# Ordering of the sync engine's weight loads at the start of the expert FFN stage

A Trainium2 kernel in raw Bass, reviewed for correctness before it was run.

## The reference

~~~python
import numpy as np
import jax
import jax.numpy as jnp
def _softmax(x, axis=-1):
    return jax.nn.softmax(x, axis=axis)
def _gelu(x):
    return jax.nn.gelu(x, approximate=True)
def _silu(x):
    return jax.nn.silu(x)
def _sigmoid(x):
    return jax.nn.sigmoid(x)
def _layernorm(x, axis=-1, eps=1e-05):
    m = jnp.mean(x, axis=axis, keepdims=True)
    v = jnp.var(x, axis=axis, keepdims=True)
    return (x - m) / jnp.sqrt(v + eps)
def _scatter_add(tgt, idx, src, axis=0):
    return tgt.at[idx].add(src)
def _segment_sum(src, seg, n):
    return jax.ops.segment_sum(src, seg, n)
kernel_name = 'mk_prb_d1_jaxref_r4_fb2474'
def setup_inputs(seed: int=0):
    np.random.seed(seed)
    _w = jnp.asarray
    def _L0_attn_setup():
        import jax, jax.numpy as jnp
        import numpy as np
        B, S, E = (2, 512, 256)
        H, D = (16, 64)
        def _attention(q, k, v):
            dtype = q.dtype
            logits = jnp.einsum('bqhd,bkhd->bhqk', q.astype(jnp.float32), k.astype(jnp.float32))
            logits = logits / jnp.sqrt(jnp.float32(q.shape[-1]))
            mask = jnp.tril(jnp.ones((q.shape[1], q.shape[1]), dtype=jnp.bool_))
            neg = jnp.asarray(-0.7 * jnp.finfo(logits.dtype).max, dtype=logits.dtype)
            logits = jnp.where(mask, logits, neg)
            probs = jax.nn.softmax(logits, axis=-1).astype(dtype)
            return jnp.einsum('bhqk,bkhd->bqhd', probs, v)
        key = jax.random.key(seed)
        k1, k2, k3 = jax.random.split(key, 3)
        x = jax.random.normal(k1, (B, S, E), dtype=jnp.float32)
        w_qkv = jax.random.normal(k2, (E, H, 3 * D), dtype=jnp.float32) * 0.01
        w_out = jax.random.normal(k3, (H, D, E), dtype=jnp.float32) * 0.01
        return {'x': x, 'w_qkv': w_qkv, 'w_out': w_out}
    _L0_attn_in = _L0_attn_setup()
    def _L0_ffn_setup():
        import jax, jax.numpy as jnp
        import numpy as np
        E = 8
        K = 2
        CAP_FACTOR = 1.0
        key = jax.random.key(seed)
        k0, k1, k2, k3 = jax.random.split(key, 4)
        B, S, M, H = (4, 512, 256, 1024)
        x = jax.random.normal(k0, (B, S, M), jnp.float32)
        wg = jax.random.normal(k1, (M, E), jnp.float32) * 0.02
        w1 = jax.random.normal(k2, (E, M, H), jnp.float32) * 0.02
        b1 = jnp.zeros((E, H), jnp.float32)
        w2 = jax.random.normal(k3, (E, H, M), jnp.float32) * 0.02
        b2 = jnp.zeros((E, M), jnp.float32)
        return {'x': x, 'wg': wg, 'w1': w1, 'b1': b1, 'w2': w2, 'b2': b2}
    _L0_ffn_in = _L0_ffn_setup()
    _d = {'L0_attn_x': _L0_attn_in['x'], 'L0_attn_w_qkv': _L0_attn_in['w_qkv'], 'L0_attn_w_out': _L0_attn_in['w_out'], 'L0_ffn_wg': _L0_ffn_in['wg'], 'L0_ffn_w1': _L0_ffn_in['w1'], 'L0_ffn_b1': _L0_ffn_in['b1'], 'L0_ffn_w2': _L0_ffn_in['w2'], 'L0_ffn_b2': _L0_ffn_in['b2']}
    _x0 = _d['L0_attn_x']
    _d['L0_attn_x'] = jax.random.normal(jax.random.fold_in(jax.random.key(seed), 1), (8, 1024, 256), dtype=_x0.dtype)
    del _x0
    return _d
def reference(L0_attn_x, L0_attn_w_qkv, L0_attn_w_out, L0_ffn_wg, L0_ffn_w1, L0_ffn_b1, L0_ffn_w2, L0_ffn_b2):
    def _L0_attn_ref(x, w_qkv, w_out):
        import jax, jax.numpy as jnp
        import numpy as np
        B, S, E = (2, 512, 256)
        H, D = (16, 64)
        def _attention(q, k, v):
            dtype = q.dtype
            logits = jnp.einsum('bqhd,bkhd->bhqk', q.astype(jnp.float32), k.astype(jnp.float32))
            logits = logits / jnp.sqrt(jnp.float32(q.shape[-1]))
            mask = jnp.tril(jnp.ones((q.shape[1], q.shape[1]), dtype=jnp.bool_))
            neg = jnp.asarray(-0.7 * jnp.finfo(logits.dtype).max, dtype=logits.dtype)
            logits = jnp.where(mask, logits, neg)
            probs = jax.nn.softmax(logits, axis=-1).astype(dtype)
            return jnp.einsum('bhqk,bkhd->bqhd', probs, v)
        qkv = jnp.einsum('bse,ehd->bshd', x, w_qkv)
        q, k, v = jnp.split(qkv, 3, axis=-1)
        out = _attention(q, k, v)
        return jnp.einsum('bshd,hde->bse', out, w_out)
    def _L0_ffn_ref(x, wg, w1, b1, w2, b2):
        import jax, jax.numpy as jnp
        import numpy as np
        E = 8
        K = 2
        CAP_FACTOR = 1.0
        B, S, M = x.shape
        N = B * S
        capacity = int(CAP_FACTOR * K * N // E)
        xt = x.reshape(N, M)
        logits = xt @ wg
        scores = jax.nn.softmax(logits, axis=-1)
        topv, topi = jax.lax.top_k(scores, K)
        topv = topv / jnp.sum(topv, axis=-1, keepdims=True)
        masks = jax.nn.one_hot(topi.T, E, dtype=jnp.int32)
        flat = masks.reshape(K * N, E)
        locs = jnp.cumsum(flat, axis=0) - 1
        pos = jnp.sum(locs * flat, axis=-1).reshape(K, N).T
        valid = pos < capacity
        gate = topv * valid.astype(topv.dtype)
        pos_c = jnp.where(valid, pos, 0)
        xk = xt[:, None, :] * valid[..., None].astype(xt.dtype)
        disp = jnp.zeros((E, capacity, M), xt.dtype)
        disp = disp.at[topi, pos_c].add(xk)
        h = jax.nn.relu(jnp.einsum('ecm,emh->ech', disp, w1) + b1[:, None, :])
        y = jnp.einsum('ech,ehm->ecm', h, w2) + b2[:, None, :]
        out = jnp.sum(gate[..., None] * y[topi, pos_c], axis=1)
        return out.reshape(B, S, M)
    x = L0_attn_x
    xn = _layernorm(x, axis=-1)
    x = x + _L0_attn_ref(xn, L0_attn_w_qkv, L0_attn_w_out) + _L0_ffn_ref(xn, L0_ffn_wg, L0_ffn_w1, L0_ffn_b1, L0_ffn_w2, L0_ffn_b2)
    return x
_drawn_inputs = setup_inputs
def setup_inputs(seed=0):
    import zlib
    import numpy as np
    out = dict(_drawn_inputs(seed))
    spreads = {'L0_ffn_b1': (0.0, 0.308), 'L0_ffn_b2': (0.0, 0.1)}
    factors = {'L0_attn_w_qkv': 8.0, 'L0_attn_w_out': 8.0}
    for name, (base, spread) in spreads.items():
        noise = np.random.default_rng([zlib.crc32(name.encode()), seed]).standard_normal(out[name].shape)
        drawn = base * np.exp(spread * noise) if base else spread * noise
        out[name] = jnp.asarray(drawn.astype(out[name].dtype))
    for name, factor in factors.items():
        out[name] = (out[name] * factor).astype(out[name].dtype)
    return out
~~~

## The kernel before

This version failed with a semaphore race:

~~~text
SemaphoreRace: SP (I-1377) increments semaphore 113:s_wload from 48 to 64 and is not ordered after PE (I-2533)'s wait for it >= 48, which can be met by SP (I-953) (incremented it to 16), SP (I-954) (incremented it to 32), SP (I-1371) (incremented it to 48) and also by SP (I-954) (incremented it to 32), SP (I-1371) (incremented it to 48) and this update: on hardware the wait may pass after either.
~~~

Parts that the change does not touch are left out, as marked.

~~~python
from contextlib import ExitStack
import numpy as np
import concourse.bass as bass
from concourse import mybir
F32, F32R, BF16 = mybir.dt.float32, mybir.dt.float32r, mybir.dt.bfloat16
U32 = mybir.dt.uint32
ALU, ACT, AX = mybir.AluOpType, mybir.ActivationFunctionType, mybir.AxisListType
P = 128
BATCH, SEQ, MODEL = 8, 1024, 256
TOKENS = BATCH * SEQ
TILES = TOKENS // P
MC = MODEL // P
HEADS, HDIM = 16, 64
PAIRS = HEADS // 2
QT = SEQ // P
EXPERTS, TOPK, HIDDEN = 8, 2, 1024
CAP = TOPK * TOKENS // EXPERTS
SLOTS = EXPERTS * CAP
HC = HIDDEN // P
EPS = 1e-5
QSCALE = HDIM ** -0.5
MASKED = -0.7 * 3.3895314e38
class Count:
    def __init__(self, sem, per, start=0):
        self.sem, self.per, self.start = sem, per, start
    def at(self, n, k):
        return n * self.per + (self.start + k)
def apart(eng, sem):
    eng.sem_inc(sem, 1)
def constants(nc, ctx):
    t = {}
    for name, dt in (("ident", F32), ("below", BF16), ("ones", BF16)):
        t[name] = ctx.enter_context(nc.sbuf_tensor(name, [P, P], dt))
    with ExitStack() as tmp:
        s_set, s_done = (tmp.enter_context(nc.semaphore(n)) for n in ("s_const_set", "s_const"))
# ... lines 36 to 47 left out
def layernorm_and_router(nc, k, x, wg, xn_dram, logits):
    UT, RING = 4, 4
    UNITS = TILES // UT
    ROUNDS = UNITS // RING
    CU = RING // 2
    CT = CU * UT
    COLS = P // UT
    xv = x.rearrange("b s m -> (b s) m").rearrange("(u t p) m -> u p t m", t=UT, p=P)
    xnv = xn_dram.rearrange("(u t p) m -> u p t m", t=UT, p=P)
    with ExitStack() as c:
        sb = lambda n, s, d=F32: c.enter_context(nc.sbuf_tensor(n, s, d))
        ps = lambda n, s: c.enter_context(nc.psum_tensor(n, s, F32))
        sem = lambda n: c.enter_context(nc.semaphore(n))
# ... lines 61 to 74 left out
        pG = two(lambda i: ps(f"pG_{i}", [P, UT, COLS]))
        s_wg, s_wz, s_eps, s_apart = sem("s_wg"), sem("s_wz"), sem("s_eps"), sem("s_apart_ln")
        in_ = [Count(sem(f"s_in{i}"), 16) for i in range(RING)]
        out_ = [Count(sem(f"s_out{i}"), 16, 16) for i in range(RING)]
# ... lines 79 to 91 left out
        DVE_TILES, POOL_TILES = range(UT - 1), range(UT - 1, UT)
# ... lines 93 to 105 left out
        def _(e):
# ... lines 107 to 113 left out
            def body(i, first, last):
                for q in range(RING):
                    u = i * RING + q
                    e.wait_ge(norm.sem, norm.at(u, 1))
                    apart(e, s_apart)
                    e.wait_ge(normp.sem, normp.at(u, 1))
                    apart(e, s_apart)
                    if not last:
                        e.dma_start(x4[q][:], xv[bass.ds(u + RING, 1)].rearrange("u p t m -> (u p) t m")).then_inc(in_[q].sem, 16)
# ... lines 123 to 127 left out
        def _(e):
            e.memset(eps[:], EPS).then_inc(s_eps, 1)
            e.memset(wg_sb[:], 0.0).then_inc(s_wz, 1)
            def aggregate(u, q):
                h, at = q // CU, q % CU * UT
                e.wait_ge(stat.sem, stat.at(u, 1))
                apart(e, s_apart)
                for t in range(at, at + UT):
                    ins = e.bn_aggr(mv[h][:, t, :], stats[h][:, t, :])
# ... lines 137 to 174 left out
        def _(e):
            def body(i, first, last):
                for q in range(RING):
                    u = i * RING + q
                    e.wait_ge(refine.sem, refine.at(2 * i + q // CU, 5))
                    apart(e, s_apart)
                    if not first:
                        e.wait_ge(out_[q].sem, out_[q].at(i - 1, 16))
                        apart(e, s_apart)
                        e.wait_ge(tr.sem, tr.at(u - RING, 1))
                        apart(e, s_apart)
                    normalise(e, q, POOL_TILES, normp)
            rounds(e, body, False)
        @block.scalar
        def _(e):
# ... lines 190 to 196 left out
            def keep(u, b):
                e.wait_ge(gt.sem, gt.at(u, 1))
                apart(e, s_apart)
                e.activation(logits[:, bass.ds(u * UT, UT), :], pG[b][:, :, 0:EXPERTS], ACT.Copy).then_inc(gtc.sem, 1)
            def body(i, first, last):
# ... lines 202 to 257 left out
def route(nc, k, logits, pick, slot_token, prefetch, biases):
    E = EXPERTS
    SLOT_TILES = SLOTS // P
    with ExitStack() as c:
        sb = lambda n, s, d=F32: c.enter_context(nc.sbuf_tensor(n, s, d))
        sem = lambda n: c.enter_context(nc.semaphore(n))
# ... lines 264 to 275 left out
        GT = 2
        GROUPS, MARKS, RING = TILES // GT, GT * TOPK, 4
# ... lines 278 to 283 left out
        pD, pN = (c.enter_context(nc.psum_tensor(n, [P, TOPK, E, TILES], F32)) for n in ("pD", "pN"))
        pS = c.enter_context(nc.psum_tensor("pS", [P, SLOT_TILES], F32))
        s_iota, s_chain, s_exp, s_hot, s_cnt, s_max = (
            sem(n) for n in ("s_iota", "s_chain", "s_exp", "s_hot", "s_cnt", "s_max"))
        s_apart = two(lambda i: sem(f"s_apart_route{i}"))
        low_ = Count(sem("s_low"), 1)
        high_ = Count(sem("s_high"), 1)
# ... lines 291 to 305 left out
        def _(e):
# ... lines 307 to 339 left out
            for j in range(TOPK):
                ins = e.tensor_tensor(rank[:, j], rank[:, j], hot[:, j].rearrange("p t e -> p e t"), ALU.mult)
            chain(ins)
            chain(e.tensor_reduce(pos[:], rank[:].rearrange("p j e t -> p j t e"), AX.X, ALU.add))
            chain(e.tensor_scalar(val[:], pos[:], float(CAP), None, ALU.is_lt))
            chain(e.tensor_tensor(pos[:], pos[:], val[:], ALU.mult))
            chain(e.scalar_tensor_tensor(col[:], down[:], -float(CAP), pos[:], ALU.mult, ALU.add))
            row = pick[:, :, 0:TOPK].rearrange("p t j -> p j t")
            chain(e.tensor_scalar(row, col[:], float(E * CAP), None, ALU.add))
            e.tensor_tensor(pick[:, :, TOPK:].bitcast(F32).rearrange("p t j -> p j t"), top[:], val[:], ALU.mult)
            e.tensor_scalar(part[0][:], row, P - 1, None, ALU.bitwise_and)
            chain(e.tensor_scalar(part[1][:], row, P.bit_length() - 1, None, ALU.logical_shift_right))
            e.tensor_copy(slot_low[:].rearrange("p t j -> p j t"), part[0][:])
            chain(e.tensor_copy(high[:], part[1][:]))
            chain(e.scalar_tensor_tensor(high[:], high[:], 1.0, val[:], ALU.add, ALU.mult))
            chain(e.tensor_scalar(slot_high[:].rearrange("p t j -> p j t"), high[:], 1.0, None, ALU.subtract))
            def marks(i, first):
                for b in range(RING):
                    g = RING * i + b
                    if not first:
                        e.wait_ge(added.sem, added.at(g - RING, 1))
                        apart(e, s_apart[0])
                    for slot, at, done_ in ((slot_high, at_high, high_), (slot_low, at_low, low_)):
                        e.tensor_tensor(at[b][:], column[:], slot[:, bass.ds(g * GT, GT), :].rearrange("p t (j o) -> p (t j) o", o=1).to_broadcast([P, MARKS, P]),
                                        ALU.is_equal).then_inc(done_.sem, 1)
            e.wait_ge(s_iota, 2)
            marks(0, True)
            with e.Fori(1, GROUPS // RING) as i:
                marks(i, False)
            e.wait_ge(added.sem, added.at(GROUPS - 1, 1))
            e.tensor_copy(slot_token[:], pS[:])
        @block.scalar
        def _(e):
            e.wait_ge(s_max, 1)
            e.activation(ex[:].rearrange("p a b -> p (a b)"), w[:].rearrange("p a b -> p (a b)"), ACT.Exp).then_inc(s_exp, 1)
            e.wait_ge(s_iota, 2)
            def puts(i, first):
                for b in range(RING):
                    g = RING * i + b
                    if not first:
                        e.wait_ge(added.sem, added.at(g - RING, 1))
                        apart(e, s_apart[1])
                    e.wait_ge(high_.sem, high_.at(g, 1))
                    apart(e, s_apart[1])
                    for t in range(GT):
                        ms = slice(t * TOPK, (t + 1) * TOPK)
                        ins = e.activation(put[b][:, ms, :], at_high[b][:, ms, :], ACT.Copy,
                                           scale=token[:, bass.ds(g * GT + t, 1)])
                    ins.then_inc(put_.sem, 1)
            puts(0, True)
            with e.Fori(1, GROUPS // RING) as i:
                puts(i, False)
        @block.tensor
        def _(e):
            for j in range(TOPK):
                e.wait_ge(s_hot, j + 1)
                flat = lambda t: t[:, j].rearrange("p e t -> p (e t)")
                by_expert = hot[:, j].rearrange("p t e -> p e t")
                e.matmul(flat(pD), k["below"][:], by_expert, start=True, stop=True)
                ins = e.matmul(flat(pN), k["ones"][:], by_expert, start=True, stop=True)
            ins.then_inc(s_cnt, 1)
            def add(i, first, last):
                for b in range(RING):
                    g = RING * i + b
                    e.wait_ge(low_.sem, low_.at(g, 1))
                    e.wait_ge(put_.sem, put_.at(g, 1))
                    for m in range(MARKS):
                        ins = e.matmul(pS[:], at_low[b][:, m, :], put[b][:, m, :], start=(first and b == 0 and m == 0),
                                       stop=(last and b == RING - 1 and m == MARKS - 1))
                    ins.then_inc(added.sem, 1)
            add(0, True, False)
            with e.Fori(1, GROUPS // RING - 1) as i:
                add(i, False, False)
            add(GROUPS // RING - 1, False, True)
def weight_loads(nc, ctx, w1, b1, w2):
    sb = lambda n, s, d=F32: ctx.enter_context(nc.sbuf_tensor(n, s, d))
    t = {"w1": sb("w1_0", [P, MC, HIDDEN]), "w2": sb("w2_0", [P, HC, MODEL]), "b1r": sb("b1r", [EXPERTS * HC, P]),
         "rows": ctx.enter_context(nc.sbuf_tensor("rows", [P, 1], U32)),
         **{n: ctx.enter_context(nc.semaphore(n)) for n in ("s_wload", "s_b1", "s_rows")}}
    def first(e):
        e.dma_start(t["w1"][:], w1[0].rearrange("(c p) h -> p c h", p=P)).then_inc(t["s_wload"], 16)
        e.dma_start(t["w2"][:], w2[0].rearrange("(c p) m -> p c m", p=P)).then_inc(t["s_wload"], 16)
    def biases(e):
        e.iota(t["rows"][:], [[0, 1]], base=0, channel_multiplier=1).then_inc(t["s_rows"], 1)
        e.wait_ge(t["s_rows"], 1)
        e.indirect_dma_start(t["b1r"][:], None, b1.rearrange("e (h p) -> (e h) p", p=P),
                             bass.IndirectOffsetOnAxis(ap=t["rows"][0:EXPERTS * HC, 0:1], axis=0)).then_inc(t["s_b1"], 16)
    return t, first, biases
class Start:
    TILES = QT + 1
    def __init__(self, nc, ctx, w_qkv, xn_dram):
        sb = lambda n, s, d=F32: ctx.enter_context(nc.sbuf_tensor(n, s, d))
        sem = lambda n: ctx.enter_context(nc.semaphore(n))
        self.wr = sb("wr", [P, MC * 2, 2 * HDIM])
        self.wh, self.wl = (sb(f"w{n}", [P, MC * 2, 2 * HDIM], F32R) for n in "hl")
        self.wvr = sb("wvr", [P, MC, 4, HDIM])
        self.wvh, self.wvl = (sb(f"wv{n}", [P, MC, 4 * HDIM], F32R) for n in "hl")
        self.late = sb("late", [P, SEQ], BF16)
        self.per = SEQ // MODEL
        self.pr = [sb(f"pr{i}", [P, SEQ]) for i in range(-(-self.TILES // self.per))]
        self.wv = w_qkv.rearrange("(c p) (g h) d -> g p c h d", p=P, h=2)
        self.wvv = w_qkv.rearrange("(c p) (g h) d -> g p c h d", p=P, h=4)
        self.xnv = xn_dram.rearrange("(t p) m -> t p m", p=P)
        self.raw_q = self.wr[:, :, 0:HDIM]
        self.wr_ = [self.wr[:, 2 * m:2 * m + 2].rearrange("p h (k d) -> p k h d", k=2) for m in range(MC)]
        self.wh_, self.wl_ = ([w[:, 2 * m:2 * m + 2].rearrange("p k (h d) -> p k h d", h=2) for m in range(MC)]
                              for w in (self.wh, self.wl))
        self.s_w, self.s_whi, self.s_wlo, self.s_late = (sem(f"s_start_{n}") for n in ("w", "whi", "wlo", "late"))
        self.s_xn = [sem(f"s_start_xn{i}") for i in range(len(self.pr))]
        self.s_yst = [sem(f"s_yst{i}") for i in range(4)]
    def load(self, e):
        for m in range(MC):
            e.dma_start(self.wr[:, 2 * m:2 * m + 2], self.wv[0][:, m, :, 0:2 * HDIM]).then_inc(self.s_w, 16)
            e.dma_start(self.wvr[:, m], self.wvv[0][:, m, :, 2 * HDIM:]).then_inc(self.s_w, 16)
        for i, room in enumerate(self.pr):
            n = min(self.per, self.TILES - self.per * i)
            e.dma_start(room[:, 0:n * MODEL].rearrange("p (t m) -> p t m", m=MODEL),
                        self.xnv[self.per * i:self.per * i + n].rearrange("t p m -> p t m")).then_inc(self.s_xn[i], 16)
    def split(self, e):
        flat = lambda w: w.rearrange("p a b -> p (a b)")
        e.memset(self.late[:], 0.0).then_inc(self.s_late, 1)
        e.wait_ge(self.s_late, 1)
        e.affine_select(self.late[:, SEQ - P:], self.late[:, SEQ - P:], [[-1, P]], ALU.is_ge, -MASKED, base=0,
                        channel_multiplier=1).then_inc(self.s_late, 1)
        e.wait_ge(self.s_w, 64)
        e.tensor_scalar(self.raw_q, self.raw_q, -QSCALE, 1.0, ALU.mult, ALU.mult).then_inc(self.s_whi, 1)
        for m in range(MC):
            e.tensor_scalar(self.wvh[:, m], flat(self.wvr[:, m]), 1.0, 1.0, ALU.mult, ALU.mult).then_inc(self.s_whi, 1)
        e.wait_ge(self.s_whi, 1 + MC)
        for m in range(MC):
            e.tensor_scalar(self.wh_[m], self.wr_[m], 1.0, 1.0, ALU.mult, ALU.mult).then_inc(self.s_whi, 1)
        e.wait_ge(self.s_whi, 1 + 2 * MC)
        for m in range(MC):
            e.tensor_tensor(self.wl_[m], self.wr_[m], self.wh_[m].bitcast(F32), ALU.subtract).then_inc(self.s_wlo, 1)
        for m in range(MC):
            e.tensor_tensor(self.wvl[:, m], flat(self.wvr[:, m]), self.wvh[:, m].bitcast(F32), ALU.subtract).then_inc(self.s_wlo, 1)
def experts(nc, k, xn_dram, slot_token, raw, w1_dram, w2_dram, b2, y_dram, start_of_next):
    GS = 512
    GROUPS = SLOTS // GS
    PER = CAP // GS
    GT = GS // P
    with ExitStack() as c:
        sb = lambda n, s, d=F32: c.enter_context(nc.sbuf_tensor(n, s, d))
        ps = lambda n, s: c.enter_context(nc.psum_tensor(n, s, F32))
        sem = lambda n: c.enter_context(nc.semaphore(n))
        two = lambda f: [f(i) for i in range(2)]
        idx = two(lambda i: sb(f"idx{i}", [P, GT], U32))
        xg = two(lambda i: sb(f"xg{i}", [P, GT, MODEL]))
        xT = two(lambda i: sb(f"xT{i}", [P, MC, GS]))
        b1r, s_b1 = raw["b1r"], raw["s_b1"]
        w1 = [raw["w1"], sb("w1_1", [P, MC, HIDDEN])]
        w2 = [raw["w2"], sb("w2_1", [P, HC, MODEL])]
        b1T = sb("b1T", [P, EXPERTS * HC])
        b1c = two(lambda i: sb(f"b1c{i}", [P, HC]))
        b2c = two(lambda i: sb(f"b2c{i}", [P, MODEL]))
        hT = two(lambda i: sb(f"hT{i}", [P, HC, GS]))
        yb = [sb(f"yb{i}", [P, MODEL]) for i in range(GT)]
        pX = two(lambda i: ps(f"pX{i}", [P, GS]))
        pH = [ps(f"pH{i}", [P, GS]) for i in range(4)]
        pY = two(lambda i: ps(f"pY{i}", [P, MODEL]))
        s_b1t, s_b1c0 = sem("s_b1t"), sem("s_b1c0")
        s_apart = two(lambda i: sem(f"s_apart_ffn{i}"))
        wload = Count(raw["s_wload"], 48)
        bias = Count(sem("s_bias"), 1)
        staged = Count(sem("s_staged"), 1)
        gat = two(lambda i: Count(sem(f"s_gat{i}"), 16 * GT))
        tX = Count(sem("s_tX"), 1)
        xt = Count(sem("s_xt"), 1)
        fH = Count(sem("s_fH"), HC)
        rl = Count(sem("s_rl"), HC)
        fY = Count(sem("s_fY"), GT)
        yv = Count(sem("s_yv"), GT)
        yst = [Count(s, 16) for s in start_of_next.s_yst]
        block = c.enter_context(nc.Block())
        NE = EXPERTS // 2
        row = lambda v, e: v[bass.ds(e, 1)]
        def loop(eng, body):
            body(0, True, False)
            with eng.Fori(1, NE - 1) as i:
                body(i, False, False)
            body(NE - 1, False, True)
        w1v = w1_dram.rearrange("e (c p) h -> e p c h", p=P)
        w2v = w2_dram.rearrange("e (c p) m -> e p c m", p=P)
        yv_d = y_dram.rearrange("(s p) m -> s p m", p=P)
        @block.sync
        def _(e):
            def load_w(x, q):
                e.dma_start(w1[q][:], row(w1v, x).rearrange("e p c h -> (e p) c h")).then_inc(wload.sem, 16)
                e.dma_start(w2[q][:], row(w2v, x).rearrange("e p c h -> (e p) c h")).then_inc(wload.sem, 16)
                e.dma_start(b2c[q][:], row(b2, x).to_broadcast([P, MODEL])).then_inc(wload.sem, 16)
            e.dma_start(b2c[0][:], b2[0:1].to_broadcast([P, MODEL])).then_inc(wload.sem, 16)
            def body(i, first, last):
                for par in range(2):
                    x = 2 * i + par
                    for g in range(PER):
                        sg, q = PER * x + g, g % 2
                        if first and par == 0 and g == 0:
                            for b in range(2):
                                apart(e, s_apart[1])
                                e.wait_ge(gat[b].sem, gat[b].at(0, 16 * GT))
                        if last and par == 1 and g == 1:
                            start_of_next.load(e)
                        for t in range(GT):
                            if first and par == 0 and g == 0:
                                continue
                            e.wait_ge(yv.sem, yv.at(sg - 1, t + 1))
                            apart(e, s_apart[1])
                            e.dma_start(row(yv_d, (sg - 1) * GT + t).rearrange("s p m -> (s p) m"), yb[t][:]).then_inc(yst[t].sem, 16)
                        if g == 0 and not (last and par == 1):
                            apart(e, s_apart[1])
                            load_w(x + 1, 1 - par)
            loop(e, body)
            for t in range(GT):
                e.wait_ge(yv.sem, yv.at(GROUPS - 1, t + 1))
                e.dma_start(yv_d[(GROUPS - 1) * GT + t], yb[t][:]).then_inc(yst[t].sem, 16)
        @block.gpsimd
        def _(e):
            def gather(sg, half, q, first=False):
                if not first:
                    e.wait_ge(gat[q].sem, gat[q].at(half - 1, 16 * GT))
                    apart(e, s_apart[0])
                    e.wait_ge(tX.sem, tX.at(sg - 2, 1))
                    apart(e, s_apart[0])
                e.tensor_copy(idx[q][:], slot_token[:, bass.ds(sg * GT, GT)]).then_inc(staged.sem, 1)
                e.wait_ge(staged.sem, staged.at(sg, 1))
                apart(e, s_apart[0])
                for t in range(GT):
                    e.indirect_dma_start(xg[q][:, t, :], None, xn_dram,
                                         bass.IndirectOffsetOnAxis(ap=idx[q][:, t:t + 1], axis=0)).then_inc(gat[q].sem, 16)
            gather(0, 0, 0, True)
            gather(1, 0, 1, True)
            def body(i, first, last):
                for par in range(2):
                    x = 2 * i + par
                    for g in range(PER):
                        sg = PER * x + g
                        if not (last and par == 1 and g >= PER - 2):
                            gather(sg + 2, i * PER + (par * PER + g) // 2 + 1, g % 2)
            loop(e, body)
            start_of_next.split(e)
        @block.tensor
        def _(e):
            def rows(sg, half, q, first=False):
                e.wait_ge(gat[q].sem, gat[q].at(half, 16 * GT))
                if not first:
                    e.wait_ge(xt.sem, xt.at(sg - 1, 1))
                for m in range(MC):
                    for t in range(GT):
                        ins = e.transpose(pX[m][:, t * P:(t + 1) * P], xg[q][:, t, m * P:(m + 1) * P], k["ident"][:])
                ins.then_inc(tX.sem, 1)
            def up(sg, par, q, hc, first):
                if hc == 0:
                    e.wait_ge(xt.sem, xt.at(sg, 1))
                if not (first and hc < 4):
                    e.wait_ge(rl.sem, rl.at(sg, hc - 3))
                ws = slice(hc * P, (hc + 1) * P)
                for m in range(MC):
                    ins = e.matmul(pH[hc % 4][:], w1[par][:, m, ws], xT[q][:, m, :], start=(m == 0), stop=(m == MC - 1))
                ins.then_inc(fH.sem, 1)
            def down(sg, par, q, t, first):
                if t == 0:
                    e.wait_ge(rl.sem, rl.at(sg, HC))
                if not (first and t < 2):
                    e.wait_ge(yv.sem, yv.at(sg, t - 1))
                ts_ = slice(t * P, (t + 1) * P)
                for hc in range(HC):
                    ins = e.matmul(pY[t % 2][:], hT[q][:, hc, ts_], w2[par][:, hc, :], start=(hc == 0), stop=(hc == HC - 1))
                ins.then_inc(fY.sem, 1)
            e.wait_ge(s_b1, 16)
            e.transpose(pY[0][:, 0:EXPERTS * HC], b1r[:], k["ident"][0:EXPERTS * HC, 0:EXPERTS * HC]).then_inc(s_b1t, 1)
            rows(0, 0, 0, True)
            e.wait_ge(s_b1c0, 1)
            def body(i, first, last):
                for par in range(2):
                    x = 2 * i + par
                    for g in range(PER):
                        sg = PER * x + g
                        start = first and par == 0 and g == 0
                        for hc in range(HC):
                            if g == 0 and hc == 0:
                                e.wait_ge(wload.sem, wload.at(x, 48))
                            up(sg, par, g % 2, hc, start)
                            if hc == 2 and not (last and par == 1 and g == PER - 1):
                                rows(sg + 1, i * PER + (par * PER + g + 1) // 2, (g + 1) % 2)
                            if hc % 2 and not start:
                                down(sg - 1, par if g else 1 - par, (g + 1) % 2, hc // 2,
                                     first and par == 0 and g == 1)
            loop(e, body)
            for t in range(GT):
                down(GROUPS - 1, 1, 1, t, False)
        @block.scalar
        def _(e):
            e.wait_ge(s_b1t, 1)
            e.activation(b1T[:], pY[0][:, 0:EXPERTS * HC], ACT.Copy).then_inc(s_b1c0, 1)
            def body(i, first, last):
                for par in range(2):
                    x = 2 * i + par
                    e.wait_ge(s_b1c0, 1)
                    e.activation(b1c[par][:], b1T[:, bass.ds(x * HC, HC)], ACT.Copy).then_inc(bias.sem, 1)
                    e.wait_ge(bias.sem, bias.at(x, 1))
                    for g in range(PER):
                        sg, q = PER * x + g, g % 2
                        for hc in range(HC):
                            e.wait_ge(fH.sem, fH.at(sg, hc + 1))
                            if hc == 0 and not (first and par == 0 and g < 2):
                                e.wait_ge(fY.sem, fY.at(sg - 2, GT))
                            e.activation(hT[q][:, hc, :], pH[hc % 4][:], ACT.Relu, bias=b1c[par][:, hc:hc + 1]).then_inc(rl.sem, 1)
            loop(e, body)
        @block.vector
        def _(e):
            def rows(sg, q, first=False):
                e.wait_ge(tX.sem, tX.at(sg, 1))
                if not first:
                    e.wait_ge(fH.sem, fH.at(sg - 2, HC))
                for m in range(MC):
                    ins = e.tensor_copy(xT[q][:, m, :], pX[m][:])
                ins.then_inc(xt.sem, 1)
            def down(sg, par, t, first):
                e.wait_ge(fY.sem, fY.at(sg, t + 1))
                if not first:
                    e.wait_ge(yst[t].sem, yst[t].at(sg - 1, 16))
                if first and t == 0:
                    e.wait_ge(wload.sem, wload.at(0, 48))
                e.tensor_tensor(yb[t][:], pY[t % 2][:], b2c[par][:], ALU.add).then_inc(yv.sem, 1)
            rows(0, 0, True)
            def body(i, first, last):
                for par in range(2):
                    x = 2 * i + par
                    for g in range(PER):
                        sg, q = PER * x + g, g % 2
                        start = first and par == 0 and g == 0
                        for hc in range(HC):
                            if hc == 2 and not (last and par == 1 and g == PER - 1):
                                rows(sg + 1, (g + 1) % 2, start)
                            if hc % 2 and not start:
                                down(sg - 1, par if g else 1 - par, hc // 2, first and par == 0 and g == 1)
            loop(e, body)
            for t in range(GT):
                down(GROUPS - 1, 1, t, False)
def attention_and_sum(nc, k, x, xn_dram, w_qkv, w_out, pick, y_dram, out, start):
    UNITS = BATCH * PAIRS
    STEPS, LAG, RING = 2 * QT, 6, 8
    HALF = 512
    HT = HALF // P
    GQ = 2 * P
    GROUPS = SEQ // GQ
    PART = 8
    PARTS = [-(-(2 * g + 2) // PART) for g in range(GROUPS)]
    AHEAD = Start.TILES
    VW = 4 * HDIM
    width = lambda s: (s // 2 + 1) * P
    shift = lambda s: P if width(s) == HALF + P else 0
    slot = lambda n, s: (n * STEPS + s) % RING
    WIDE = STEPS - STEPS // GROUPS
    BL = 32
    QUARTERS = P // BL
    CH = [[b for b in (min(HT, s // 2 + 1), s // 2 + 1 - HT) if b > 0] for s in range(WIDE)]
    FIRST_CH = [sum(len(x) for x in CH[:s]) for s in range(WIDE + 1)]
    CHUNKS = FIRST_CH[WIDE]
    assert all(FIRST_CH[4 * g] % 2 == 0 for g in range(GROUPS))
    KEPT_BY_ACT = {1, 10, 11, 13, 15}
    KEPT_BY_DVE = set(range(CHUNKS)) - KEPT_BY_ACT
    STEP_OF = {'p0': 0, 'v0': 1, 'xn': 1, 'v1': 4, 'p1': 6, 'p2': 6, 'p3': 6, 'o2': 9, 'o3': 12, 'o0': 14, 'o1': 15}
    BANK_OF = {'p0': 0, 'p1': 1, 'p2': 0, 'p3': 2, 'o2': 2, 'xn': 0, 'v0': 2, 'o3': 2, 'v1': 0, 'o0': 2, 'o1': 2}
    SHORT = 2 * HT
    BEFORE = ["p0", "p1", "p2", "p3", "v0", "v1"]
    BY_ACT = {"p0", "p1", "p2", "p3", "xn", "v0", "v1"}
    BY_DVE = {"p0", "p1", "p2", "p3", "xn", "o0", "o1", "o2", "o3"}
    POOL_AT = {'place0': 2, 'place1': 3, 'fetch0': 5, 'fetch1': 6, 'weigh': 9, 'add': 11, 'total': 15, 'split_w': 7, 'split_wv': 5}
    def pieces(n):
        if n < 0:
            return BEFORE
        there = {"p": n + 1 < UNITS, "x": n + AHEAD < TILES, "v": n + 1 < UNITS}
        return [p for p in STEP_OF if there.get(p[0], n < UNITS if p in ("o0", "o1") else n > 0)]
    class Pieces:
        def __init__(self, sem_, own):
            self.sem, self.value, at = sem_, {}, 0
            for n in range(-1, UNITS + 1):
                for p in pieces(n):
                    at += p in own
                    self.value[n, p] = at
        def at(self, n, name):
            return self.value[n, name]
    with ExitStack() as c:
        sb = lambda n, s, d=F32: c.enter_context(nc.sbuf_tensor(n, s, d))
        ps = lambda n, s: c.enter_context(nc.psum_tensor(n, s, F32))
        sem = lambda n: c.enter_context(nc.semaphore(n))
        two = lambda f: [f(i) for i in range(2)]
        qh, ql, kh, kl = (two(lambda i: sb(f"{n}{i}", [P, SEQ], F32R)) for n in ("qh", "ql", "kh", "kl"))
        vv = two(lambda i: sb(f"vv{i}", [P, QT, VW]))
        pT_even, pT_odd = (sb(f"pT{g}", [P, 2, QT - 2 + 2 * g, GQ]) for g in range(2))
        pT = [[t[:, h] for t in (pT_even, pT_odd)] for h in range(2)]
        wide = pT_odd[:].rearrange("p h k q -> p (h k q)").rearrange("p (a x r) -> p a x r", x=4, a=QUARTERS)
        sq = sb("squares", [P, QUARTERS, 4, QT, BL])
        pr = start.pr + [sb(f"pr{i}", [P, SEQ]) for i in range(len(start.pr), RING)]
        negm, rsum, rinv = (sb(n, [P, RING]) for n in ("negm", "rsum", "rinv"))
        late = start.late
        oh, ol = (two(lambda i: sb(f"o{n}{i}", [P, GQ], F32R)) for n in "hl")
        xnh, xnl = (sb(f"xn{n}", [P, 2 * QT, MC, P], F32R) for n in "hl")
        xnt = sb("xnt", [P, MODEL])
        wr, wh, wl, wvr, wvh, wvl = start.wr, start.wh, start.wl, start.wvr, start.wvh, start.wvl
# ... lines 741 to 744 left out
        S = two(lambda i: ps(f"S{i}", [P, SEQ]))
        T = two(lambda i: ps(f"T{i}", [P, HALF]))
        O = ps("O", [P, GQ])
# ... lines 748 to 759 left out
        with ExitStack() as pre:
            psem = lambda n: pre.enter_context(nc.semaphore(n))
            s_tr, s_hi, s_lo = (psem(n) for n in ("s_ptr", "s_phi", "s_plo"))
            CT = start.per
# ... lines 764 to 819 left out
        SQUARE_LAG = 3
        squaring = lambda n, s: (n, s - SQUARE_LAG) if s >= SQUARE_LAG else (n - 1, s - SQUARE_LAG + STEPS)
        AFTER = [13, 14, 19, 27]
# ... lines 823 to 829 left out
        OH_LATER, OL_LATER = 0, 0
        before = lambda n, s, d: (n, s - d) if s >= d else (n - 1, s - d + STEPS)
        ALL = [(n, s) for n in range(UNITS) for s in range(STEPS)]
        END = [(UNITS, s) for s in range(16)]
# ... lines 834 to 898 left out
        def _(e):
# ... lines 900 to 923 left out
            def turn_xn(n):
                W = work_bank("xn")
# ... lines 926 to 996 left out
            def values(n, g, part):
# ... lines 998 to 1010 left out
                KT = 2 * g + 2
# ... lines 1012 to 1048 left out
        def _(e):
# ... lines 1050 to 1054 left out
            def work(n, name):
                W = work_bank(name)
# ... lines 1057 to 1093 left out
        def _(e):
# ... lines 1095 to 1109 left out
            def work(n, name):
                W = work_bank(name)
# ... lines 1112 to 1251 left out
def program(nc, x, w_qkv, w_out, wg, w1, b1, w2, b2, out):
    xn_dram = nc.dram_tensor("xn", (TOKENS, MODEL), F32).ap()
    y_dram = nc.dram_tensor("y", (SLOTS, MODEL), F32).ap()
    with ExitStack() as c:
        k = constants(nc, c)
        pick = c.enter_context(nc.sbuf_tensor("pick", [P, TILES, 4], U32))
        start = Start(nc, c, w_qkv, xn_dram)
        with ExitStack() as c1:
            slot_token = c1.enter_context(nc.sbuf_tensor("slot_token", [P, SLOTS // P], U32))
            raw, first_weights, biases = weight_loads(nc, c1, w1, b1, w2)
            with ExitStack() as c2:
                logits = c2.enter_context(nc.sbuf_tensor("logits", [P, TILES, EXPERTS], F32))
# ... lines 1264 to 1267 left out
_INS = ["L0_attn_x", "L0_attn_w_qkv", "L0_attn_w_out", "L0_ffn_wg", "L0_ffn_w1", "L0_ffn_b1", "L0_ffn_w2", "L0_ffn_b2"]
def kernel(**inputs):
# ... lines 1270 to 1273 left out
    for name in _INS:
        a = np.ascontiguousarray(inputs[name])
        arrays[f"in_{name}"] = a
        args.append(nc.dram_tensor(f"in_{name}", a.shape, mybir.dt.from_np(a.dtype), kind="ExternalInput").ap())
    out = nc.dram_tensor("out", (BATCH, SEQ, MODEL), F32, kind="ExternalOutput").ap()
# ... lines 1279 to 1282 left out
~~~

## The change

The expert stage double-buffers w1, w2 and the b2 row, and counts all of their loads on one semaphore, `s_wload`, at 48 per expert. Expert 0's w1 and w2 are prefetched in an earlier stage. The change makes the sync engine wait for the first finished hidden-layer product (`fH.at(0, 1)`) before it issues expert 1's loads. Those loads can then add to `s_wload` only after the tensor engine has passed its wait for expert 0's 48.

~~~diff
--- before.py
+++ after.py
@@ -536,8 +536,10 @@
                         if first and par == 0 and g == 0:
                             for b in range(2):
                                 apart(e, s_apart[1])
                                 e.wait_ge(gat[b].sem, gat[b].at(0, 16 * GT))
+                            apart(e, s_apart[1])
+                            e.wait_ge(fH.sem, fH.at(0, 1))
                         if last and par == 1 and g == 1:
                             start_of_next.load(e)
                         for t in range(GT):
                             if first and par == 0 and g == 0:
~~~

## The check

The check is the build for the chip, then a run in the instruction-level simulator with its race detector on. The run must end, and the outputs must be finite and agree with the reference within bounds. The ways it can end:

A. it passes
B. a data race: two accesses to the same memory (SBUF, PSUM or DRAM) that nothing orders, a PSUM bank conflict among them
C. a semaphore race: a wait that different increments can meet, or an increment or clear that is not ordered with a wait and can change what the wait sees
D. deadlock or hang: instructions wait on each other for ever, whether the build finds the cycle, the simulator stops, or the run times out
E. NaN or inf turns up in an output or on the way
F. wrong values: finite, but they differ from the reference by more than the check allows
G. a read of memory that was never written or still holds another tile's data, or an access out of bounds
H. the build refuses the kernel: no space, an operand or instruction that the hardware rules do not allow, or a check of the builder such as low-precision accumulation
I. the chip stops the program with an error

## The review, before the run

**The reported race.** PE's first `wload.at(x, 48)` is a wait for 48. It is meant to be met by w1_0, w2_0 and `b2c[0]`, at 16 each. DMA completions are not FIFO, so 16 from expert 1's w1 load could stand in for a missing one.

The new chain starts with PE's wait at `g == 0 and hc == 0`. Next comes `up(0, …, hc=0)`, whose second matmul carries `then_inc(fH.sem, 1)`. SP then passes `wait_ge(fH.sem, fH.at(0, 1))`, which is 0·8+1 = 1, and only then runs `load_w(1, 1)`. All three of expert 1's increments now follow PE's wait. PE alone increments fH, in order, so the new wait has a single meaning.

**The other wait on `s_wload`.** DVE's `down` for group 0 also waits for 48, and nothing puts expert 1's loads after that wait. Expert 1's increments nevertheless follow all three of expert 0's, through PE's wait and fH. Any set that contains 1377's update therefore also contains the full 48.

DVE has also already taken tX(1). PE raises it at `hc == 2` of group 0, after PE's own wload wait. The DVE wait is redundant and not ambiguous, provided the detector uses happens-before as its message suggests.

**Later experts.** At expert x ≥ 1, SP issues `load_w(x + 1)` after `yv.at(sg - 1, t + 1)` for all four t, with sg = 4x. PE issues `down(sg - 1, …)` at hc 1, 3, 5 and 7 of sg, after its wload wait at hc 0. The loads therefore follow the wait for 48(x+1), in the peeled bodies and in `Fori` alike. The same yv waits show that w1, w2 and b2c of expert x−1 are no longer read.

**Deadlock.** SP issues the `b2c[0]` load before the body, and w1_0 and w2_0 were issued earlier, so wload can reach 48. The first `up` also needs xt(0), hence tX(0), gat[0] and the Pool gather, plus `s_b1c0`. None of these depends on a later SP instruction. For hc < 4 the rl wait is skipped, so fH reaches 1. SP's first store waits on yv(0), which does not need expert 1's weights.

**SP's gat waits.** gather(2) and gather(3) increment gat without being ordered after SP's wait for 64. Pool waits for the same 64 before issuing them, and they also follow PE's wait through tX. No other set of increments can meet SP's wait.

**Buffers checked:**
- xg and idx: gather waits for gat of the previous half and for tX(sg−2).
- pX: PE waits xt(sg−1). xT: DVE waits fH(sg−2, 8).
- pH: `rl.at(sg, hc - 3)` frees the bank used four steps earlier.
- hT: ACT waits fY(sg−2, 4).
- pY: `yv.at(sg, t - 1)` covers t−2. The b1 transpose in pY[0] is closed by `s_b1c0`.
- yb: DVE waits `yst[t].at(sg - 1, 16)`. SP's next store follows yv, so these increments are ordered too.
- b2c on DVE: reached through PE's wload wait and then fY.

**PSUM banks.** pX (2), pH (4) and pY (2) make eight if each tensor takes its own bank. Were the two 1 KiB pY tensors packed into one bank, PE writing pY[1] would collide with DVE reading pY[0]. The count of exactly eight, and the similar partly used pG pair in the router stage that already ran, argue for bank-sized allocation.

**Build.** `fH` is defined before the block, the new wait is static in the peeled first body, and `apart` separates it from its neighbours. It adds no SBUF, PSUM or semaphore.

**Timing and numerics.** Expert 1's loads start later, but expert 0 still has almost four groups of fp32 matmuls to hide them. No value is changed.

**Least trusted place.** The previous run stopped early in this stage, so the hand-over to attention is the least certain. The last yb stores may still be in flight when the expert buffers are released, and `s_yst` in code not shown can order that reuse. The DVE wait on wload comes second.

Chances: A 70%, B 9%, C 8%, D 3%, E 1%, F 5%, G 2%, H 1%, I 1%.

Forecast: A.

## The result

The version read memory that it had not written, or went out of bounds.

~~~text
RuntimeError: Attempt to read data for sbuf tensor yb3 (id: 102) accessed memory that's potentially conflicting with
  - squares (line 726, 
~~~

## The repair

A later version passed the same check. Against the failing version:

~~~diff
--- before.py
+++ after.py
@@ -440,18 +440,19 @@
         self.wv = w_qkv.rearrange("(c p) (g h) d -> g p c h d", p=P, h=2)
         self.wvv = w_qkv.rearrange("(c p) (g h) d -> g p c h d", p=P, h=4)
         self.xnv = xn_dram.rearrange("(t p) m -> t p m", p=P)
         self.raw_q = self.wr[:, :, 0:HDIM]
         self.wr_ = [self.wr[:, 2 * m:2 * m + 2].rearrange("p h (k d) -> p k h d", k=2) for m in range(MC)]
         self.wh_, self.wl_ = ([w[:, 2 * m:2 * m + 2].rearrange("p k (h d) -> p k h d", h=2) for m in range(MC)]
                               for w in (self.wh, self.wl))
         self.s_w, self.s_whi, self.s_wlo, self.s_late = (sem(f"s_start_{n}") for n in ("w", "whi", "wlo", "late"))
         self.s_xn = [sem(f"s_start_xn{i}") for i in range(len(self.pr))]
+        self.yb = [sb(f"yb{i}", [P, MODEL]) for i in range(4)]
         self.s_yst = [sem(f"s_yst{i}") for i in range(4)]
     def load(self, e):
         for m in range(MC):
             e.dma_start(self.wr[:, 2 * m:2 * m + 2], self.wv[0][:, m, :, 0:2 * HDIM]).then_inc(self.s_w, 16)
             e.dma_start(self.wvr[:, m], self.wvv[0][:, m, :, 2 * HDIM:]).then_inc(self.s_w, 16)
         for i, room in enumerate(self.pr):
             n = min(self.per, self.TILES - self.per * i)
             e.dma_start(room[:, 0:n * MODEL].rearrange("p (t m) -> p t m", m=MODEL),
                         self.xnv[self.per * i:self.per * i + n].rearrange("t p m -> p t m")).then_inc(self.s_xn[i], 16)
@@ -487,19 +488,19 @@
         xg = two(lambda i: sb(f"xg{i}", [P, GT, MODEL]))
         xT = two(lambda i: sb(f"xT{i}", [P, MC, GS]))
         b1r, s_b1 = raw["b1r"], raw["s_b1"]
         w1 = [raw["w1"], sb("w1_1", [P, MC, HIDDEN])]
         w2 = [raw["w2"], sb("w2_1", [P, HC, MODEL])]
         b1T = sb("b1T", [P, EXPERTS * HC])
         b1c = two(lambda i: sb(f"b1c{i}", [P, HC]))
         b2c = two(lambda i: sb(f"b2c{i}", [P, MODEL]))
         hT = two(lambda i: sb(f"hT{i}", [P, HC, GS]))
-        yb = [sb(f"yb{i}", [P, MODEL]) for i in range(GT)]
+        yb = start_of_next.yb
         pX = two(lambda i: ps(f"pX{i}", [P, GS]))
         pH = [ps(f"pH{i}", [P, GS]) for i in range(4)]
         pY = two(lambda i: ps(f"pY{i}", [P, MODEL]))
         s_b1t, s_b1c0 = sem("s_b1t"), sem("s_b1c0")
         s_apart = two(lambda i: sem(f"s_apart_ffn{i}"))
         wload = Count(raw["s_wload"], 48)
         bias = Count(sem("s_bias"), 1)
         staged = Count(sem("s_staged"), 1)
         gat = two(lambda i: Count(sem(f"s_gat{i}"), 16 * GT))
~~~

## Which parts matter

Each of these was run through the same check:

- only the part of the repair at lines 449 to 449 (from `self.s_yst = [sem(f"s_yst{i}") for i in range(4)]`) of the failing version: was refused by the build ("ValueError: Tensor name 'yb0' already used (TensorDebugInfo(tensor_name='yb0', format='NC', shape=VecI64([128, 256]))) /   line 1282, in kernel: program(nc, *args, out) /   line 1269, in program: experts(nc, k, xn_dram, slot_token, raw, w1, w2, b2, y_dram, start)")

## Why

**Where the fault is.** In `experts`, `yb = [sb(f"yb{i}", [P, MODEL]) for i in range(GT)]` allocates through the function's own `ExitStack` `c`. The four buffers are therefore given back when that stack closes. The last statements of the sync engine's code still use them:

`e.wait_ge(yv.sem, yv.at(GROUPS - 1, t + 1))`
`e.dma_start(yv_d[(GROUPS - 1) * GT + t], yb[t][:]).then_inc(yst[t].sem, 16)`

The wait shows that DVE has written `yb[t]`. Nothing printed in `experts` waits for the store that follows it.

**The arithmetic.** CAP is 2·8192/8 = 2048, SLOTS is 16384 and GROUPS is 16384/512 = 32. Each `yst[t]` therefore rises to 32·16 = 512. The only printed waits on it are DVE's `yst[t].at(sg - 1, 16)`, made before it refills `yb[t]`. The largest has sg = 31 and asks for 30·16 + 16 = 496. Stores 0 to 30 of each buffer are thus waited for, because a refill follows them. Store 31 has no refill after it and so no wait.

**How the message comes about.** The sync engine issues the last four stores and reaches the end of its code with them possibly in flight. The stack closes, and `attention_and_sum` allocates `squares`, which is 4·4·8·32 fp32 elements, or 16 KiB per partition. Part of it lies where `yb3` was. A store's read of `yb3` then touches bytes that the checker sees as conflicting with `squares`, and it refuses the read. By the count above, store 31 is the one left unordered.

The semaphores behind `yst` live in `Start`, which is entered on `program`'s outer stack, so they outlive `experts`. Their count crosses the stage boundary, while the bytes the stores read do not. `start.pr`, which `start_of_next.load(e)` fills from inside `experts`, is allocated in `Start` and has no such gap.

**The change under review.** The `fH` wait has no part in this. The same allocation and the same last stores stand in the version before, whose run ended on the semaphore race. With the wait added, the first failure reported is no longer that race.

**The repair.** `self.yb = [sb(f"yb{i}", [P, MODEL]) for i in range(4)]` in `Start` and `yb = start_of_next.yb` in `experts` move the buffers to the outer stack. They keep their own bytes beside `squares`, so a late store reads what DVE wrote. This cures the reuse and does not merely quiet the checker. It costs 4 KiB per partition held outside the expert stage too.

Both lines are needed. The run of the `Start` line alone was refused with "Tensor name 'yb0' already used", because `experts` still made its own `yb0`. The second line alone would name an attribute that does not exist (not run).

A wait in `experts`' sync code for `yst[t].at(GROUPS - 1, 16)` on every t, after the last stores, might also serve. It would hold the sync engine's code of this stage until the stores have finished; whether the other engines' first writes of the next stage follow that wait rests on how the block's end orders the engines (not run).

**Not settled.** The message is cut off, so other conflicting tensors may have been listed. It does not show why `yb3` is named and not another buffer. What the left-out lines of `attention_and_sum` wait for on `s_yst` is not shown either.

## On a chip

It could do harm: the DMA page of the Trainium skill says that only the full semaphore increment shows a transfer finished, so a write to `squares` before that could put wrong data into the last rows of y, without an error. Whether the first write to `squares` can come that early rests on lines left out above, so actual harm on a chip is not shown.

## The review in hindsight

The review named the right place: "The last yb stores may still be in flight when the expert buffers are released, and `s_yst` in code not shown can order that reuse." It then forecast A and gave G 2%, so a suspicion that no printed line closed got little weight, even if part of the 9% on B was meant for it.

The check that stopped short is the buffer line "yb: DVE waits `yst[t].at(sg - 1, 16)`. SP's next store follows yv, so these increments are ordered too." What it says is true, but it checks reuse inside the loop and stops there. For store 31 there is no next refill: DVE's last wait is for 496 and the semaphore ends at 512.

The printed code showed the rest. `yb` is allocated on `experts`' stack, while `s_yst` and `pr` sit in `Start`. A list of which objects in flight at the end of `experts` outlive its stack would have singled out `yb`. The left-out attention lines could have held an ordering wait, so certainty was not available, but the weight on G was too small.

The semaphore argument for the new `fH` wait met no contradiction: the race was not what this run reported first.

## What to carry to other kernels

When a stage ends with stores still in flight, compare the final value of each completion semaphore with the largest value anyone waits for before the stage's buffers are released. A wait that guards a refill does not cover a last use that no refill follows. A semaphore that outlives the stage does not keep the buffer alive: check either that the source buffer's scope outlives the transfer, or that whatever first writes the reused bytes is ordered after a wait for the transfer's full increment. When a change removes the error that ended the last run, review the code after that point as if it had never run.
